# A change to a kernel

A Trainium2 kernel in raw Bass. Each change is traced through the code before it is run; then its result is given, and at the end why.

## The inputs

From the reference program:

~~~python
kernel_name = 'mk_decoder_preln_d1_seqx_r4_4c4cb6'
~~~

The reference program's inputs, by name, type and shape:

~~~text
x: float32 [4, 512, 512]
ctx_2048: float32 [4, 64, 512]
itok_Sx4_0_63: int32 [512, 4]
L0_attn_Wq: float32 [512, 1536]
L0_attn_Wk: float32 [512, 1536]
L0_attn_Wv: float32 [512, 3072]
L0_attn_conv_q: float32 [1536, 4]
L0_attn_conv_k: float32 [1536, 4]
L0_attn_conv_v: float32 [3072, 4]
L0_attn_Wb: float32 [512, 16]
L0_attn_Wa: float32 [512, 16]
L0_attn_A_log: float32 [16]
L0_attn_dt_bias: float32 [16]
L0_attn_Wg: float32 [512, 3072]
L0_attn_norm_weight: float32 [192]
L0_attn_Wo: float32 [3072, 512]
L0_xattn_desc_router: float32 [64, 512]
L0_xattn_W_q: float32 [512, 512]
L0_xattn_b_q: float32 [512]
L0_ffn_gate_w: float32 [2048, 512]
L0_ffn_gate_b: float32 [2048]
L0_ffn_val_w: float32 [2048, 512]
L0_ffn_val_b: float32 [2048]
L0_ffn_out_w: float32 [512, 2048]
L0_ffn_out_b: float32 [512]
~~~

## The kernel

This version passes the check below. Parts that the changes do not touch are left out, as marked.

~~~python
from contextlib import ExitStack
import numpy as np
import concourse.bass as bass
from concourse import mybir
P = 128
F32 = mybir.dt.float32
F16 = mybir.dt.float16
BF16 = mybir.dt.bfloat16
I32 = mybir.dt.int32
U32 = mybir.dt.uint32
ALU = mybir.AluOpType
ACT = mybir.ActivationFunctionType
AXX = mybir.AxisListType.X
ds = bass.ds
B, T, D = 4, 512, 512
H, DK, DV = 16, 96, 192
KC = D // P
NT = B * T // P
CH = T // P
HB = P // 2
# ... lines 21 to 23 left out
FF = 4 * D
# ... lines 25 to 45 left out
C_B = 16
N_BLOCK = B * P // C_B
C_IB = C_ALL
C_HOST = C_IB + C_B * C_B
R_STRIDE = C_B * P + C_B
I_STRIDE = C_B * HB + C_B
def shape_constants():
# ... lines 53 to 59 left out
    c[:, C_IE:C_IE + P] = (r % HB) == (t // C_B % 2 * 2 * C_B + t % C_B)
    for u in range(2):
        c[:, C_MK + u] = (r % HB // C_B == 2 * u + 1)[:, 0]
    c[:, C_MK + 2] = (r % HB >= HB // 2)[:, 0]
    e = np.arange(C_B * C_B)[None, :]
    c[:, C_IB:] = e // C_B == e % C_B
# ... lines 66 to 76 left out
def stage_norm_and_scalars(nc, io, keep):
    x_sb, hhi, hlo, sc, dec, cst, bank, M, cb = (keep[k] for k in ("x", "hhi", "hlo", "sc", "dec", "cst", "bank", "M", "cb"))
    with ExitStack() as ctx:
        def sb(name, shape, dt=F32):
            return ctx.enter_context(nc.sbuf_tensor("n_" + name, shape, dt))
# ... lines 82 to 86 left out
        half = sb("half", [P, NT])
# ... lines 88 to 146 left out
        def _(pool):
            nc.gpsimd.memset(ones[:, :], 1.0).then_inc(g_small, 1)
            nc.gpsimd.memset(half[:, :], -0.5).then_inc(g_small, 1)
# ... lines 150 to 152 left out
            nc.gpsimd.tensor_tensor(rstd[:, :], var[:, :], half[:, :], ALU.pow).then_inc(g_small, 1)
# ... lines 154 to 158 left out
            nc.gpsimd.tensor_tensor(wabl[:, :, :], wab[:, :, :], wabh[:, :, :], ALU.subtract).then_inc(g_small, 1)
# ... lines 160 to 162 left out
        def _(v):
# ... lines 164 to 187 left out
            def four(i):
                for p in range(4):
                    if not isinstance(i, int):
                        v.wait_ge(hT_ready, i * 4 + p - 3)
                    nc.vector.tensor_scalar(hn[p][:, :], x_sb[:, ds(i * 4 + p, 1), :].squeeze(1), mv[:, ds(i * 4 + p, 1), 0],
                                            rstd[:, ds(i * 4 + p, 1)], ALU.subtract, ALU.mult).then_inc(hn_ready, 1)
                for p in range(4):
                    v.wait_ge(hi_ready, i * 4 + p + 1)
                    hs = ds((i * 4 + p) * P, P)
                    nc.vector.scalar_tensor_tensor(out=hlo[:, :, hs], in0=quad[p][:, :].rearrange("p (k t) -> p k t", k=KC),
                                                   scalar=SH, in1=hhi[:, :, hs], op0=ALU.mult, op1=ALU.subtract).then_inc(lo_ready, 1)
# ... lines 199 to 234 left out
        def _(a):
            def four(i):
                for p in range(4):
                    a.wait_ge(hT_ready, i * 4 + p + 1)
                    nc.scalar.activation(hhi[:, :, ds((i * 4 + p) * P, P)], quad[p][:, :].rearrange("p (k t) -> p k t", k=KC),
                                         ACT.Copy, scale=SH).then_inc(hi_ready, 1)
# ... lines 241 to 250 left out
            nc.scalar.activation(M[:, :, :].rearrange("p k n -> p (k n)"), bank[6][:, 0:KC * NSET], ACT.Copy, scale=float(D) ** -0.5).then_inc(M_ready, 1)
# ... lines 252 to 255 left out
        def _(pe):
# ... lines 257 to 268 left out
            for t in range(NT):
                terms = [(x, w, k) for x, w in ((hhi, wabh), (hhi, wabl), (hlo, wabh)) for k in range(KC)]
                for n, (x, w, k) in enumerate(terms):
# ... lines 272 to 310 left out
def stage_delta_rule(nc, io, keep):
    x_sb, hhi, hlo, sc, dec, cst, bank, gam, tern_in, tern_out, smv = (keep[k] for k in ("x", "hhi", "hlo", "sc", "dec", "cst", "bank", "gam", "tern", "tern_out", "smv"))
    with ExitStack() as ctx:
        def sb(name, shape, dt=F32):
            return ctx.enter_context(nc.sbuf_tensor("d_" + name, shape, dt))
        def sem(name):
            return ctx.enter_context(nc.semaphore("d_" + name))
        st = sb("st", [P, KC * DV + 2 * D])
        st_a = st[:, 0:KC * QKV].rearrange("p (k n) -> p k n", k=KC)
        st_g = st[:, 0:KC * DV].rearrange("p (k n) -> p k n", k=KC)
        st_o = st[:, KC * DV:].rearrange("p (i n) -> p i n", i=2)
        wa = [[sb(f"wa{q}{s}", [P, KC, QKV], F16) for s in "hl"] for q in range(2)]
        wg = [sb(f"wg{s}", [P, KC, DV], F16) for s in "hl"]
        wo = [[sb(f"wo{q}{s}", [P, 2, D], F16) for s in "hl"] for q in range(2)]
        nw = sb("nw", [P, 2])
# ... lines 326 to 343 left out
        Gm = sb("Gm", [P, B, P])
        E = sb("E", [P, B, P])
        UB = sb("UB", [P, B, P])
        Em = [sb(f"Em{q}", [P, B, P]) for q in range(2)]
        LT = [sb(f"LT{q}", [P, B, P]) for q in range(2)]
        PT = sb("PT", [P, B, P])
        Lb = sb("Lb", [N_BLOCK, C_B * C_B])
        XTb = sb("XTb", [N_BLOCK, C_B * C_B])
        Xb = sb("Xb", [N_BLOCK, C_B * C_B])
        prod = sb("prod", [N_BLOCK, 2 * C_B * C_B])
# ... lines 354 to 361 stand in the diff
        Dl = sb("Dl", [P, B, DV])
        K2 = sb("K2", [P, B, DK])
        thg = sb("thg", [P, 2 * DV])
        gate = sb("gate", [P, B, DV])
        O = sb("O", [P, B, DV])
        on = sb("on", [P, B, DV])
        junk = sb("junk", [P, B, DV])
        diag = junk[:, :, :].rearrange("p b v -> p (b v)")[:, 0:B * P].rearrange("p (b t) -> p b t", b=B)
        sso = sb("sso", [P, B])
        ms = sb("ms", [P, B])
        rn = sb("rn", [P, B])
        ohl = sb("ohl", [P, B, 3, P], F16)
        onT = sb("onT", [P, 3, B, P], F16)
# ... lines 375 to 381 left out
        ring = nc.dram_tensor("lt_blocks", (N_BLOCK * R_STRIDE,), F32).ap()
        img = [nc.dram_tensor(f"x_blocks{q}", (N_BLOCK * I_STRIDE,), F32).ap() for q in range(2)]
        names = """par_in st_a_in st_g_in st_o_in wa_high wg_high
            const_ready wa_ready wg_ready wo_ready
# ... lines 386 to 388 left out
            ks_done qs_done W_ready qs_read yps_done Y16_ready Y_ready xps_done X_ready x21_done XT_ready
# ... lines 390 to 397 left out
        def hold(eng, sem, value):
            eng.wait_ge(sem, value)
            if not isinstance(value, int):
                eng.sem_inc(held[str(eng.engine)], 1)
        def past(eng, name, value):
            if not isinstance(value, int):
                if eng.engine == nc.vector.engine:
                    eng.wait_ge(s[name], value)
                else:
                    hold(eng, s[name], value)
# ... lines 408 to 410 left out
        def _(sp):
            def load_a(h):
# ... lines 413 to 415 left out
                for name, at, w, lo, n in (("Wq", Q_AT, DK, 0, DK), ("Wv", V_AT, DV, 0, VM), ("Wk", K_AT, DK, 0, DK),
                                           ("Wv", VE_AT, DV, VM, DV - VM)):
                    src = io["L0_attn_" + name].rearrange("(k p) n -> p k n", p=P)
                    sp.dma_start(st_a[:, :, at:at + n], src[:, :, ds(h * w + lo, n)]).then_inc(s["st_a_in"], 16)
            nwt = io["L0_attn_norm_weight"].rearrange("(p one) -> p one", one=1)
            sp.dma_start(nw[:, 0:1], nwt[0:P]).then_inc(s["par_in"], 16)
            for h in range(2):
                sp.dma_start(nw[h * HB:(h + 1) * HB, 1:2], nwt[P:DV]).then_inc(s["par_in"], 16)
# ... lines 424 to 432 left out
            def load_go(k):
                hold(sp, s["wa_ready"], min(k + 2, H) if isinstance(k, int) else k + 2)
                sp.dma_start(st_g, io["L0_attn_Wg"].rearrange("(k p) n -> p k n", p=P)[:, :, ds(k * DV, DV)]).then_inc(s["st_g_in"], 16)
                sp.dma_start(st_o[:, 0, :], io["L0_attn_Wo"][ds(k * DV, P), :]).then_inc(s["st_o_in"], 16)
                for h in range(2):
                    sp.dma_start(st_o[h * HB:(h + 1) * HB, 1, :], io["L0_attn_Wo"][ds(k * DV + P, HB), :]).then_inc(s["st_o_in"], 16)
            rows = ring.rearrange("(b x) -> b x", b=B)[:, 0:P * P].rearrange("b (p e) -> p b e", p=P)
            blocks = ring.rearrange("(q x) -> q x", q=N_BLOCK)[:, 0:C_B * P].rearrange("q (r e) -> q r e", e=P)[:, :, 0:C_B]
# ... lines 441 to 454 left out
            def gather(st):
# ... lines 456 to 458 left out
                sp.dma_start(rows, LT[q][:, :, :]).then_inc(s["L_moved"], 16)
                past(sp, "L_moved", 32 * m + 16)
                past(sp, "rec_done", 13 * m)
                sp.dma_start(Lb[:, :].rearrange("q (r e) -> q r e", e=C_B), blocks).then_inc(s["L_moved"], 16)
            def scatter(st):
                m = st.n + 1
                past(sp, "X_loaded", 64 * m)
                for at, tile, name, value in ((1, XTb, "rec_done", 13 * m + 13), (0, Xb, "Xb_ready", m + 1)):
                    past(sp, name, value)
                    dst = img[at].rearrange("(q x) -> q x", q=N_BLOCK)[:, 0:C_B * HB].rearrange("q (r e) -> q r e", e=HB)[:, :, 0:C_B]
                    sp.dma_start(dst, tile[:, :].rearrange("q (r e) -> q r e", e=C_B)).then_inc(s["X_stored"], 16)
                past(sp, "X_stored", 32 * m + 32)
# ... lines 471 to 477 stand in the diff
                if st.c == 1 and st.recur and st.k + 2 < H:
                    load_a(st.k + 2)
                if st.c == CH - 1 and st.k + 1 < H:
                    load_go(st.k + 1)
                if st.turn:
                    gather(st)
                    for i in done_jobs(st, 0):
                        next_weights(i + 1)
                    scatter(st)
                    for i in done_jobs(st, 1):
                        next_weights(i + 1)
            next_weights(0)
            hold(sp, s["const_ready"], 3)
            for q in range(2):
                sp.dma_start(img[q].rearrange("(p f) -> p f", p=P), XT[:, :, :].rearrange("p b t -> p (b t)")[:, 0:N_BLOCK * I_STRIDE // P]).then_inc(s["block_in"], 16)
            sp.dma_start(XTb[:, :], io["cst"][0:N_BLOCK, C_IB:C_HOST]).then_inc(s["block_in"], 16)
            sp.wait_ge(s["block_in"], 48)
            all_steps(step)
        @block.gpsimd
        def _(pool):
            def prepare():
                nc.gpsimd.memset(mhalf[:, :], -0.5).then_inc(s["const_ready"], 1)
                nc.gpsimd.memset(phalf[:, :], 0.5).then_inc(s["const_ready"], 1)
                nc.gpsimd.memset(XT[:, :, :], 0.0).then_inc(s["const_ready"], 1)
                nc.gpsimd.memset(Y32[:, :, :], 0.0).then_inc(s["const_ready"], 1)
# ... lines 503 to 508 stand in the diff
                nc.gpsimd.memset(nround[:, :], -ROUND).then_inc(s["const_ready"], 1)
            def exponents(n):
                past(pool, "dif_done", n)
                nc.gpsimd.tensor_tensor(Gm[:, :, :], over(U, 1, B),
                                        over(sc[:, G_, ds(n, 1), :].squeeze(1), 2, P), ALU.mult).then_inc(s["Gm_ready"], 1)
            def key_decay(m, q):
                hold(pool, s["Dn_ready"], 5 * m + 5)
                past(pool, "Em_ready", m)
                nc.gpsimd.tensor_tensor(UB[:, :, :], over(cst[:, C_NU:C_NU + P], 1, B), over(Dn[:, :], 2, P), ALU.mult).then_inc(s["kappa_done"], 1)
                nc.gpsimd.tensor_scalar(sse[:, :], nsse[:, :], -1.0, None, ALU.mult).then_inc(s["kappa_done"], 1)
                past(pool, "E_ready", m + 1)
                hold(pool, s["kappa_done"], 4 * m + 2)
# ... lines 521 to 524 left out
            def values(m, q):
                hold(pool, s["kappa_done"], 4 * m + 3)
# ... lines 527 to 531 left out
            def step(st):
# ... lines 533 to 545 left out
                if st.recur:
                    past(pool, "su_done", 2 * n)
                    for i in range(B):
                        nc.gpsimd.tensor_scalar(K2[:, i, :], tok[st.p][:, i, K_AT:K_AT + DK], Em[st.p][:, i, P - 1:P], None,
                                                ALU.mult).then_inc(s["K2_ready"], 1)
                if st.turn:
                    past(pool, "tok_read", B * m + B)
                    past(pool, "ss_done", m)
                    nc.gpsimd.tensor_tensor(sq[:, :, :], tok[st.pm][:, :, Q_AT:Q_AT + DK], tok[st.pm][:, :, Q_AT:Q_AT + DK],
                                            ALU.mult).then_inc(s["sq_done"], 1)
                    values(m, st.pm)
# ... lines 557 to 568 stand in the diff
                if j == 0 and st.cp == 0 and part == 0:
                    past(pe, "wa_ready", st.kp + 1)
                if part == 0:
                    past(pe, "conv_done", 7 * (3 * m + j - 1))
                terms = [(w, x, k) for w, x in ((0, hhi), (1, hhi), (0, hlo)) for k in range(KC)]
                each = len(terms) // parts
                for e in range(part * each, (part + 1) * each):
                    w, x, k = terms[e]
                    last = nc.tensor.matmul(acc[:, :], wa[st.wp][w][:, k, t * P:(t + 1) * P],
                                            x[:, k, :].rearrange("p (b t) -> p b t", b=B)[:, :, st.cp * P:(st.cp + 1) * P],
                                            start=(e == 0), stop=(e == len(terms) - 1))
                if part == parts - 1:
                    last.then_inc(s["proj_done"], 1)
            def to_tokens(st, i):
# ... lines 583 to 586 left out
                if i == 0 and st.n == TERN - 1:
                    past(pe, "fsum_ready", 1)
                    for e, at in enumerate((C_U, C_GT)):
# ... lines 590 to 592 left out
                for t in range(3):
                    src = qT[(st.c + 1) % CH][:, i, :] if t == 0 else yv[st.pm][:, t - 1, i, :]
                    last = nc.tensor.transpose(bank[2][:, t * P:(t + 1) * P], src, ident)
# ... lines 596 to 614 left out
                past(pe, "gate_ready", 2 * n)
                past(pe, "silu_done", 3 * n + 2)
                for i in range(B):
                    last = nc.tensor.matmul(bank[7][:, i * P:(i + 1) * P], key[:, i, :], qT[st.c][0:DK, i, :], start=True, stop=True)
                last.then_inc(s["qk_done"], 1)
            half = (slice(0, HB), slice(HB, P))
            lev = bank[3]
            def even(a):
                return a.rearrange("p (u w e) -> p u w e", w=2, e=C_B)[:, :, 0, :]
            def odd(a):
                return a.rearrange("p (u w e) -> p u w e", w=2, e=C_B)[:, :, 1, :]
# ... lines 626 to 633 stand in the diff
                for i in range(B):
                    for hf in half:
                        nc.tensor.matmul(lev[hf, P + i * 32:P + (i + 1) * 32], XT[hf, i, hf], Y16[hf, i, :, 0, :], start=True, stop=True)
                        last = nc.tensor.matmul(lev[hf, 2 * P + i * 32:2 * P + (i + 1) * 32], Y16[hf, i, :, :, :].rearrange("p u w e -> p (u w e)"),
# ... lines 638 to 647 stand in the diff
                for i in range(B):
                    nc.tensor.matmul(lev[0:HB, i * 32:(i + 1) * 32], XT[0:HB, i, 0:HB], Y32[0:HB, i, 0:32], start=True, stop=True)
                    for h, hf in enumerate(half):
                        last = nc.tensor.matmul(lev[hf, P + i * 32:P + (i + 1) * 32], Y32[hf, i, :], XT[hf, i, h * HB + 32:(h + 1) * HB],
# ... lines 652 to 665 stand in the diff
                if 0 in tiles:
                    if st.c == 0 and pair == 0:
                        pe.wait_ge(s["wg_ready"], st.k + 1)
                    past(pe, "qs_read", B * n + 2 * pair + 2)
                    past(pe, "x_added", B * n - 3 + pair)
                for i in tiles:
                    tile = (2 * pair + i) * CH + st.c
                    terms = [(x, w, k) for x, w in ((hhi, 0), (hhi, 1), (hlo, 0)) for k in range(KC)]
                    for e, (x, w, k) in enumerate(terms):
                        last = nc.tensor.matmul(bank[(4, 7)[pair]][:, i * DV:(i + 1) * DV], x[:, k, tile * P:(tile + 1) * P], wg[w][:, k, :],
                                                start=(e == 0), stop=(e == len(terms) - 1))
                if 1 in tiles:
                    last.then_inc(s["gate_done"], 1)
            def pair_of(st, done, pair, at, lhsT, rhs, rows=P, product=True):
# ... lines 680 to 682 left out
                for i in range(2):
                    e = 2 * pair + i
                    last = nc.tensor.matmul(bank[at][0:rows, i * DV:(i + 1) * DV], lhsT(e), rhs(e), start=True, stop=True)
                last.then_inc(s[done], 1)
            def turn_output(st, part):
                n = st.n
                past(pe, "low_ready", n)
                if part == 0 and st.turn:
                    past(pe, "LT_ready", B * n + 2 * B)
                if part == 1 and st.recur:
                    past(pe, "W_ready", B * n + 4)
                for e, g in enumerate(((0, 1), (2,))[part]):
                    for i in range(B):
                        last = nc.tensor.transpose(bank[6 - part][:, :].bitcast(F16)[:, (e * B + i) * P:(e * B + i + 1) * P],
                                                   ohl[:, i, g, :], idh[:, :])
                last.then_inc(s["onT_done"], 1)
            def output(st, i):
                n = st.n
                if i == 0:
                    past(pe, "onT_ready", 2 * n)
                    past(pe, "wo_ready", st.k + 1 if st.c else st.k)
                if i < 2 and st.recur:
                    past(pe, "qs_read", B * n + 2 * i + 2)
                if i < 2 and not st.recur:
# ... lines 707 to 713 stand in the diff
            def step(st):
                n, c = st.n, st.c
                key, qry = yv[st.p][0:DK, 1, :, :], qT[c]
                def proj(j, part=0, parts=1):
                    if st.project:
                        projection(st, j, part, parts)
                def turn(i):
# ... lines 721 to 730 stand in the diff
                    turn(1)
                    proj(1)
                    turn(2)
                    turn(3)
                    proj(2)
                    if st.output:
                        turn_output(st, 0)
                        turn_output(st, 1)
                        for i in range(B):
                            output(st, i)
# ... lines 741 to 757 stand in the diff
                turn(2)
                x_join(st)
                past(pe, "PT_ready", n + 1)
                pair_of(st, "qs_done", 1, 7, lambda i: qry[0:DK, i, :], lambda i: S[:, i, :], product=c > 0)
                turn(3)
                if st.output:
                    turn_output(st, 0)
                    turn_output(st, 1)
                proj(2)
                if st.output:
                    for i in range(B):
# ... lines 769 to 775 left out
                pair_of(st, "d_done", 0, 6, lambda i: XT[:, i, :], lambda i: V[st.p][:, i, :])
                gates(st, 1, (0,))
                past(pe, "x_added", B * n)
                pair_of(st, "d_done", 1, 5, lambda i: XT[:, i, :], lambda i: V[st.p][:, i, :])
# ... lines 780 to 787 left out
                pair_of(st, "su_done", 0, 4, lambda i: K2[:, i, :], lambda i: Dl[:, i, :], rows=DK, product=c < CH - 1)
                if st.turn:
                    past(pe, "tok_read", B * n + 2 * B)
                pair_of(st, "su_done", 1, 2, lambda i: K2[:, i, :], lambda i: Dl[:, i, :], rows=DK, product=c < CH - 1)
            all_steps(step)
        @block.scalar
        def _(a):
            def tap0(st, j):
# ... lines 796 to 798 left out
                nc.scalar.activation(y[(st.p + j) % 2][:, :, :].rearrange("p b t -> p (b t)"), bank[(st.p + j) % 2][:, :], ACT.Copy,
# ... lines 800 to 805 left out
            def high_a(h, q):
                a.wait_ge(s["st_a_in"], (h + 1) * 64)
                past(a, "proj_done", (h - 1) * 3 * CH)
                nc.scalar.activation(wa[q][0][:, :, :], st_a[:, :, :], ACT.Copy, scale=SW).then_inc(s["wa_high"], 1)
            def high_g(k):
                a.wait_ge(s["st_g_in"], k * 16 + 16)
                past(a, "gate_done", 2 * CH * k)
                nc.scalar.activation(wg[0][:, :, :], st_g[:, :, :], ACT.Copy, scale=SW).then_inc(s["wg_high"], 1)
            def high_o(k, q):
                a.wait_ge(s["st_o_in"], k * 48 + 48)
                past(a, "wo_done", B * CH * (k - 1))
                for i in range(2):
                    nc.scalar.activation(wo[q][0][:, i, :], st_o[:, i, :], ACT.Copy, scale=nw[:, i:i + 1]).then_inc(s["wo_high"], 1)
            def ternary(i):
# ... lines 820 to 825 left out
                nc.scalar.activation(fw[:, :], fw[:, :], ACT.Copy, scale=rgam[:, j // N_C:j // N_C + 1], bias=ROUND).then_inc(s["fw_done"], 1)
# ... lines 827 to 830 left out
            def tokens(st, i):
# ... lines 832 to 834 left out
                    past(a, "V_ready", m - 1)
                    past(a, "K2_ready", B * st.n)
                nc.scalar.activation(tok[st.pm][:, i, :], bank[2][:, 0:QKV], ACT.Copy).then_inc(s["tok_read"], 1)
            def step(st):
                n = st.n
                def decay():
                    past(a, "dif_done", n + 2)
                    past(a, "Em_ready", n + 1)
                    past(a, "LT_ready", B * n + B)
                    nc.scalar.activation(E[:, :, :].rearrange("p b t -> p (b t)"), bank[5][:, :], ACT.Exp).then_inc(s["E_ready"], 1)
# ... lines 845 to 852 stand in the diff
                            last = nc.scalar.activation(XT[hf, :, at:at + C_B],
                                                        lev[hf, 2 * P:3 * P].rearrange("p (b u e) -> p b u e", u=2, e=C_B)[:, :, u, :], ACT.Copy)
                        last.then_inc(s["X_ready"], 1)
                def copy_y32():
                    past(a, "yps_done", 3 * n + 2)
                    nc.scalar.activation(Y32[:, :, 0:32], lev[:, 3 * P:4 * P].rearrange("p (b e) -> p b e", b=B), ACT.Copy,
# ... lines 859 to 872 stand in the diff
                def turn_block():
                    m = n + 1
                    past(a, "rec_done", 13 * m + 13)
                    past(a, "X_stored", 32 * m)
                    nc.scalar.activation(Xb[:, :].rearrange("q (i j) -> q i j", i=C_B), XTb[:, :].rearrange("q (j i) -> q i j", i=C_B),
                                         ACT.Copy).then_inc(s["Xb_ready"], 1)
                def read_qs(pair):
                    past(a, "O_ready", 2 * n)
                    past(a, "qs_done", 2 * n + pair + 1)
                    if st.c == 0:
                        a.sem_inc(s["qs_read"], 2)
                        return
                    for i in (2 * pair, 2 * pair + 1):
                        nc.scalar.activation(Q[:, i, :], bank[(4, 7)[pair]][:, (i % 2) * DV:(i % 2 + 1) * DV], ACT.Copy,
# ... lines 887 to 891 left out
                def read_d(pair):
                    past(a, "d_done", 2 * n + pair + 1)
                    past(a, "su_done", 2 * n)
                    nc.scalar.activation(Dl[:, 2 * pair:2 * pair + 2, :].rearrange("p b v -> p (b v)"), bank[6 - pair][:, 0:2 * DV],
                                         ACT.Copy).then_inc(s["D_ready"], 1)
# ... lines 897 to 904 left out
                def high():
                    past(a, "on_ready", B * n)
                    past(a, "onT_done", 2 * n - 2)
                    nc.scalar.activation(ohl[:, :, :, :].rearrange("p b g t -> p b (g t)")[:, :, 0:DV], on[:, :, :],
                                         ACT.Copy).then_inc(s["high_ready"], 1)
                def read_onT(part):
                    past(a, "onT_done", 2 * n - 1 + part)
                    past(a, "wo_done", B * n - B)
                    w = (2, 1)[part]
                    nc.scalar.activation(onT[:, 2 * part:2 * part + w, :, :].rearrange("p g b t -> p (g b t)"),
                                         bank[6 - part][:, :].bitcast(F16)[:, 0:w * B * P], ACT.Copy).then_inc(s["onT_ready"], 1)
# ... lines 916 to 922 left out
                        high_a(st.k + 2, st.ws)
                    if place == 1 and st.c == CH - 1 and st.k + 1 < H:
                        high_o(st.k + 1, 1 - st.wk)
                P_, T_, R_, O_ = st.project, st.turn, st.recur, st.output
                for go, what in ((T_, decay), (P_, lambda: tap0(st, 0)), (True, lambda: heads(0)), (T_, lambda: jobs(0)), (R_, copy_x32), (T_, lambda: tokens(st, 0)),
                                 (R_, copy_y32), (P_, lambda: tanh(st, 0)), (R_, copy_x64), (T_, lambda: tokens(st, 1)), (O_, high), (P_, lambda: tap0(st, 1)),
                                 (R_, copy_yj), (R_, lambda: read_qs(0)), (T_, lambda: tokens(st, 2)), (R_, join), (R_, lambda: read_qs(1)),
                                 (T_, lambda: tokens(st, 3)), (O_, lambda: read_onT(0)), (O_, lambda: read_onT(1)),
                                 (P_, lambda: tap0(st, 2)), (P_, lambda: tanh(st, 1)), (True, lambda: heads(1)), (T_, lambda: jobs(1)), (R_, lambda: gate_tanh(0)),
                                 (R_, lambda: read_d(0)), (R_, lambda: read_d(1)), (T_, turn_block), (P_, lambda: tanh(st, 2)),
# ... lines 933 to 939 stand in the diff
        def _(v):
            def low_a(h, q):
                v.wait_ge(s["wa_high"], h + 1)
                nc.vector.scalar_tensor_tensor(out=wa[q][1][:, :, :], in0=st_a[:, :, :], scalar=SW, in1=wa[q][0][:, :, :],
                                               op0=ALU.mult, op1=ALU.subtract).then_inc(s["wa_ready"], 1)
            def low_g(k):
                v.wait_ge(s["wg_high"], k + 1)
                nc.vector.scalar_tensor_tensor(out=wg[1][:, :, :], in0=st_g[:, :, :], scalar=SW, in1=wg[0][:, :, :],
# ... lines 948 to 956 stand in the diff
                if tap == 1:
                    v.wait_ge(s["tap0_done"], q + 1)
                else:
                    v.wait_ge(s["conv_done"], 7 * q + tap - 1)
                yy, pp = y[(st.p + j) % 2], bank[(st.p + j) % 2][:, :].rearrange("p (b t) -> p b t", b=B)
                nc.vector.scalar_tensor_tensor(out=yy[:, :, tap:], in0=pp[:, :, 0:P - tap], scalar=cw[:, ds(st.kp, 1), t, 3 - tap],
                                               in1=yy[:, :, tap:], op0=ALU.mult, op1=ALU.add).then_inc(s["conv_done"], 1)
                if tap < 3:
                    return
                if st.cp:
# ... lines 967 to 987 left out
            def step(st):
                n, m, c = st.n, st.n + 1, st.c
                def y16():
                    v.wait_ge(s["yps_done"], 3 * n + 1)
                    for u in range(2):
                        here = slice(u * C_B, (u + 1) * C_B)
# ... lines 994 to 1017 left out
                def square(tile, w, row, col):
                    t = tile[:, :]
                    return bass.AP(tensor=t.tensor, offset=t.offset + row * C_B + col, ap=[list(t.ap[0]), [2 * w * (C_B + 1), C_B // (2 * w)], [C_B, w], [1, w]])
                def recursion(i):
# ... lines 1022 to 1027 left out
                    elif i < 5:
                        corner, a, b = square(XTb, 2, 0, 2), square(XTb, 2, 0, 0)[:, :, 0, 1:2], square(XTb, 2, 2, 2)[:, :, 0, :]
                        M = square(Lb, 2, 0, 2)
                        t = part[:, 0:C_B // 2].rearrange("q (g i) -> q g i", i=2)
# ... lines 1032 to 1039 left out
                    else:
                        w, kind = 4 << ((i - 5) // 4), (i - 5) % 4
                        g = C_B // (2 * w)
                        prods, parts = prod[:, 0:g * w * w * w], part[:, 0:g * w * w]
# ... lines 1044 to 1067 left out
                def out_pair(pair):
# ... lines 1069 to 1071 left out
                    two = slice(2 * pair, 2 * pair + 2)
# ... lines 1073 to 1077 left out
                def masked():
# ... lines 1079 to 1081 left out
                    for i in range(B):
                        nc.vector.scalar_tensor_tensor(out=LT[st.pm][:, i, :], in0=bank[6][:, i * P:(i + 1) * P], scalar=Dn[:, i:i + 1],
# ... lines 1084 to 1112 left out
                def low():
# ... lines 1114 to 1116 left out
                    nc.vector.tensor_tensor(ohl[:, :, 2, :], on[:, :, 0:P], ohl[:, :, 0, :], ALU.subtract)
                    nc.vector.tensor_tensor(flat[:, :, DV:2 * P], on[:, :, P:DV], flat[:, :, P:DV], ALU.subtract).then_inc(s["low_ready"], 1)
# ... lines 1119 to 1144 left out
                        low_o(st.k, st.wk)
                    if place == 1 and c == CH - 2 and st.k + 2 < H:
                        low_a(st.k + 2, st.ws)
                for go, what in ((T_, keyscale), (T_, masked), (R_, y16), (P_, lambda: conv(st, 0, 1)), (P_, lambda: conv(st, 0, 2)), (R_, products), (P_, lambda: conv(st, 0, 3)),
                                 (R_, lambda: w_pair(0)), (R_, lambda: w_pair(1)), (n == TERN - 1, magnitudes), (True, lambda: lows(0)), (P_, lambda: silu(st, 0)), (O_, gated), rec(0), rec(1),
                                 rec(2), rec(3), (O_, low), (P_, lambda: conv(st, 1, 1)), (P_, lambda: conv(st, 1, 2)), rec(4),
                                 (P_, lambda: conv(st, 1, 3)), rec(5), (T_, norms), rec(6), (True, lambda: lows(1)), (P_, lambda: silu(st, 1)), rec(7),
                                 (O_, lambda: add_x(0)), rec(8), (O_, lambda: add_x(1)), rec(9), (P_, lambda: conv(st, 2, 1)), rec(10),
                                 (O_, lambda: add_x(2)), rec(11), (O_, lambda: add_x(3)), (n >= NS - 2, token_stats), rec(12), (P_, lambda: conv(st, 2, 2)),
                                 (R_, lambda: gate_pair(0)), (P_, lambda: conv(st, 2, 3)), (P_, lambda: silu(st, 2)),
                                 (R_, lambda: out_pair(0)), (R_, lambda: out_pair(1)), (R_, state), (R_, lambda: gate_pair(1))):
# ... lines 1156 to 1162 stand in the diff
def stage_sets(nc, io, keep):
    x_sb, cst, bank, ffn_mv, M, cb, smv, gam = (keep[k] for k in ("x", "cst", "bank", "ffn_mv", "M", "cb", "smv", "gam"))
    with ExitStack() as ctx:
        def sb(name, shape, dt=F32):
            return ctx.enter_context(nc.sbuf_tensor("s_" + name, shape, dt))
        def sem(name):
            return ctx.enter_context(nc.semaphore("s_" + name))
        ctxs = sb("ctxs", [NSET, B, D])
        stats = sb("stats", [P, B, 6])
        var = sb("var", [P, CH, B])
        half = sb("half", [P, B])
# ... lines 1174 to 1192 left out
        rows = nc.dram_tensor("gate_rows", (3, FF), BF16).ap()
# ... lines 1194 to 1200 left out
        def _(sp):
# ... lines 1202 to 1206 left out
            for w, dst in enumerate((keep["wgT"][:, :, :].rearrange("p k (f d) -> p (k f) d", d=D),
# ... lines 1208 to 1210 left out
            sp.dma_start(rows.rearrange("r (p j) -> p r j", p=P), gpart[:, :, :]).then_inc(s["rows_out"], 16)
            sp.wait_ge(s["rows_out"], 16)
            for lo, n in ((0, 3), (3, 2), (5, 1)):
                sp.dma_start(keep["grow"][lo:lo + n, :], rows[0:n, :]).then_inc(keep["ffn_in"], 16)
        @block.gpsimd
        def _(pool):
            nc.gpsimd.memset(half[:, :], -0.5).then_inc(s["half_ready"], 1)
# ... lines 1218 to 1221 left out
            for c in range(CH):
                pool.wait_ge(s["var_ready"], c + 1)
                nc.gpsimd.tensor_tensor(rstd[:, c, :], var[:, c, :], half[:, :], ALU.pow).then_inc(s["rstd_ready"], 1)
# ... lines 1225 to 1274 left out
        def _(a):
            def copies(c):
                for i in range(B):
# ... lines 1278 to 1280 left out
                    nc.scalar.activation(xT[c % 2 * B + i][:, :, :].rearrange("p k t -> p (k t)"), bank[i][:, :], ACT.Copy).then_inc(s["xT_ready"], 1)
# ... lines 1282 to 1284 left out
            def weights(c):
# ... lines 1286 to 1288 left out
                nc.scalar.activation(wT[c % 2][:, :, :].rearrange("n b t -> n (b t)"), bank[4 + c][0:NSET, :], ACT.Copy).then_inc(s["wT_ready"], 1)
# ... lines 1290 to 1299 left out
        def _(v):
            def select(c):
# ... lines 1302 to 1310 left out
                nc.vector.tensor_tensor(gap[:, c, :], top[:, c, :, 1], top[:, c, :, 0], ALU.subtract).then_inc(s["gap_ready"], 1)
# ... lines 1312 to 1354 left out
            nc.vector.tensor_tensor(gres[:, :], gs[:, :], gpart[:, 0, :], ALU.subtract).then_inc(s["part_done"], 1)
# ... lines 1356 to 1358 left out
            nc.vector.tensor_tensor(gpart[:, 2, :], gres[:, :], gpart[:, 1, :], ALU.subtract).then_inc(s["part_done"], 1)
# ... lines 1360 to 1367 left out
def stage_ffn(nc, io, keep):
# ... lines 1369 to 1371 left out
    with ExitStack() as ctx:
        def sb(name, shape, dt=F32):
            return ctx.enter_context(nc.sbuf_tensor("f_" + name, shape, dt))
# ... lines 1375 to 1378 left out
        half = sb("half", [P, NT])
# ... lines 1380 to 1413 left out
        def _(pool):
            nc.gpsimd.memset(half[:, :], -0.5).then_inc(s["gsmall"], 1)
            nc.gpsimd.tensor_scalar(var[:, :], mv[:, :, 1], LN_EPS, None, ALU.add).then_inc(s["gsmall"], 1)
            pool.wait_ge(s["gsmall"], 2)
            nc.gpsimd.tensor_tensor(rstd[:, :], var[:, :], half[:, :], ALU.pow).then_inc(s["gsmall"], 1)
            nc.gpsimd.tensor_copy(idb[:, :], cst[:, C_ID:C_ID + P]).then_inc(s["gsmall"], 1)
            def split(t):
# ... lines 1421 to 1425 left out
                nc.gpsimd.tensor_tensor(s2[:, :], scale.broadcast_to([P, 2]), s6[:, 0:2], ALU.subtract).then_inc(s["split_link"], 1)
# ... lines 1427 to 1429 left out
                nc.gpsimd.tensor_tensor(s6[:, 5:6], s2[:, 0:1], s6[:, 3:4], ALU.subtract).then_inc(s["split_link"], 1)
            def product(t, f):
                fsl = slice(f * 512, (f + 1) * 512)
# ... lines 1433 to 1447 left out
        def _(a):
            def round_h(t):
                a.wait_ge(s["hn_ready"], t + 1)
                past(a, s["hq_ready"], t)
                nc.scalar.activation(hr[:, :], hn[:, :], ACT.Copy, scale=g4[t % 2][:, 2:3], bias=ROUND).then_inc(s["hr_ready"], 1)
            def turned_h(t):
# ... lines 1454 to 1456 left out
                nc.scalar.activation(hqT[t % 2][:, :, :].rearrange("p k t -> p (k t)"), turned[:, 0:D], ACT.Copy).then_inc(s["hT_ready"], 1)
                nc.scalar.activation(s6T[t % 2][:, :], turned[0:6, D:D + P], ACT.Copy).then_inc(s["hT_ready"], 1)
            def silu(t, f):
                fsl = slice(f * 512, (f + 1) * 512)
# ... lines 1461 to 1465 left out
            def round_a(t, h):
                hsl = slice(h * HF, (h + 1) * HF)
                a.wait_ge(s["scale_ready"], t + 1)
                nc.scalar.activation(zg[t % 2][:, hsl], zv[t % 2][:, hsl], ACT.Copy, scale=a4[:, 2:3], bias=ROUND).then_inc(s["round_ready"], 1)
            def turned_a(t, h):
                a.wait_ge(s["aqT_done"], 2 * t + h + 1)
                past(a, s["out_done"], t)
                nc.scalar.activation(aqT[:, h * 8:(h + 1) * 8, :].rearrange("p k t -> p (k t)"), bank[(6, 4)[h]][:, :].bitcast(BF16),
                                     ACT.Copy).then_inc(s["aqT_ready"], 1)
# ... lines 1475 to 1499 left out
        def _(pe):
# ... lines 1501 to 1509 left out
            def hidden(t, f):
                if f == 0:
                    pe.wait_ge(s["hT_ready"], 2 * t + 2)
                fsl = slice(f * 512, (f + 1) * 512)
# ... lines 1514 to 1553 left out
        def _(v):
            def norm(t):
# ... lines 1556 to 1561 left out
                link(nc.vector.tensor_scalar(hn[:, :], x_sb[:, t, :], mv[:, t, 0:1], rstd[:, t:t + 1], ALU.subtract, ALU.mult), 1)
# ... lines 1563 to 1570 left out
            def quantize(t):
                v.wait_ge(s["hr_ready"], t + 1)
                past(v, s["hT_done"], t)
                nc.vector.tensor_scalar(hq[:, :], hr[:, :], ROUND, 127.0, ALU.subtract, ALU.min).then_inc(s["hq_ready"], 1)
            def value(t, f):
                fsl = slice(f * 512, (f + 1) * 512)
# ... lines 1577 to 1598 left out
            def quantize_a(t, h):
                hsl = slice(h * HF, (h + 1) * HF)
                v.wait_ge(s["round_ready"], 2 * t + h + 1)
                past(v, s["aqT_done"], 2 * t - 1 + h)
                nc.vector.tensor_scalar(aq[:, hsl], zg[t % 2][:, hsl], ROUND, 127.0, ALU.subtract, ALU.min).then_inc(s["aq_ready"], 1)
# ... lines 1604 to 1660 left out
        for name, shape, dt in (("wgT", [P, KC, FF], BF16), ("wvT", [P, KC, FF], BF16), ("woT", [P, N_C, D], BF16),
                                ("grow", [6, FF], BF16), ("vb", [P, FF], F32), ("ob", [P, D], F32)):
            keep[name] = ctx.enter_context(nc.sbuf_tensor(name, shape, dt))
        keep["ffn_mv"] = ctx.enter_context(nc.sbuf_tensor("ffn_mv", [P, NT, 2], F32))
        stage_sets(nc, io, keep)
        stage_ffn(nc, io, keep)
_INS = ["x", "ctx_2048", "itok_Sx4_0_63", "L0_attn_Wq", "L0_attn_Wk", "L0_attn_Wv", "L0_attn_conv_q", "L0_attn_conv_k",
        "L0_attn_conv_v", "L0_attn_Wb", "L0_attn_Wa", "L0_attn_A_log", "L0_attn_dt_bias", "L0_attn_Wg", "L0_attn_norm_weight",
        "L0_attn_Wo", "L0_xattn_W_q", "L0_xattn_b_q", "L0_ffn_gate_b", "L0_ffn_val_b", "L0_ffn_out_b"]
def kernel(**inputs):
    import numpy as _np
# ... lines 1672 to 1678 stand in the diff
        arrays[f"in_{name}_dram"] = a
        io[name] = nc.dram_tensor(f"in_{name}_dram", a.shape, _mybir.dt.from_np(a.dtype), kind="ExternalInput").ap()
    for name in ("gate_w", "val_w", "out_w"):
        a = _np.ascontiguousarray(_np.asarray(inputs[f"L0_ffn_{name}"]).T)
        arrays[f"turned_{name}"] = a
        io[name + "T"] = nc.dram_tensor(f"turned_{name}", a.shape, _mybir.dt.from_np(a.dtype), kind="ExternalInput").ap()
    a = _np.ascontiguousarray(_np.asarray(inputs["L0_xattn_desc_router"]).T)
    arrays["turned_router"] = a
    io["routerT"] = nc.dram_tensor("turned_router", a.shape, _mybir.dt.from_np(a.dtype), kind="ExternalInput").ap()
    arrays["shape_constants"] = shape_constants()
    io["cst"] = nc.dram_tensor("shape_constants", arrays["shape_constants"].shape, _mybir.dt.float32, kind="ExternalInput").ap()
    io["out"] = nc.dram_tensor("out_0_dram", (B, T, D), _mybir.dt.float32, kind="ExternalOutput").ap()
# ... lines 1691 to 1693 left out
~~~

## The check

Each version is built for the chip and then run in the instruction-level simulator with its race detector on. The run must end, and the outputs must be finite and agree with the reference within bounds. A version can fail by a data race, a semaphore race, a deadlock, NaN or inf, wrong values, a read of memory that it has not written, or a refusal by the build. The simulator fills memory that was never written with NaN and refuses most reads of bytes that still belong to an earlier tile.

## Change 1, to the kernel above

~~~diff
--- before.py
+++ after.py
@@ -354,8 +354,8 @@
         part = sb("part", [N_BLOCK, C_B * C_B // 4])
         Y16 = sb("Y16", [P, B, 2, 2, C_B])
         Y32 = sb("Y32", [P, B, HB])
-        YJ = sb("YJ", [P, B, HB])
-        X = sb("X", [P, B, HB])
+        YJ = sb("YJ", [P, B + 1, HB])
+        X = sb("X", [P, 2, B, HB])
         XT = sb("XT", [P, B, P])
         S = sb("S", [DK, B, DV])
         Q = sb("Q", [P, B, DV])
@@ -471,7 +471,7 @@
                 past(sp, "d_done", 2 * m)
                 for h in range(2):
                     hf, at = slice(h * HB, (h + 1) * HB), h * (HB // C_B) * I_STRIDE
-                    for tile, src in ((XT[hf, :, hf], img[1]), (X[hf, :, :], img[0])):
+                    for tile, src in ((XT[hf, :, hf], img[1]), (X[hf, h, :, :], img[0])):
                         src = src.rearrange("(b x) -> b x", b=B)[:, at:at + HB * HB].rearrange("b (p e) -> p b e", p=HB)
                         sp.dma_start(tile, src).then_inc(s["X_loaded"], 16)
             def step(st):
@@ -503,6 +503,11 @@
                 nc.gpsimd.tensor_tensor(Y16[:, :, :, :, :].rearrange("p b u w e -> p b (u w e)"), over(ident[:, 0:HB], 1, B),
                                         over(ident[:, HB:P], 1, B), ALU.add).then_inc(s["const_ready"], 1)
                 nc.gpsimd.tensor_copy(idh[:, :], ident).then_inc(s["const_ready"], 1)
+                nc.gpsimd.memset(YJ[:, :, :], 0.0).then_inc(s["const_ready"], 1)
+                hold(pool, s["const_ready"], 7)
+                for e, tile in enumerate((X[HB:P, 0, :, :], wo[0][1][HB:P, 1, :], wo[1][1][HB:P, 1, :])):
+                    nc.gpsimd.memset(tile, 0.0).then_inc(s["const_ready"], 1)
+                    hold(pool, s["const_ready"], 8 + e)
                 hold(pool, s["par_in"], 16 * 8)
                 nc.gpsimd.tensor_scalar(cw[:, :, :, :], cw[:, :, :, :], 0.5 / SHW, None, ALU.mult).then_inc(s["const_ready"], 1)
                 nc.gpsimd.tensor_scalar(nw[:, :], nw[:, :], SW, None, ALU.mult).then_inc(s["const_ready"], 1)
@@ -557,12 +562,11 @@
                     past(pool, "ss_done", m + 1)
                     nc.gpsimd.tensor_scalar(epsq[st.pm][:, :], ss[:, :], EPS, EPS * DK * NORM, ALU.add, ALU.mult).then_inc(s["kappa_done"], 1)
             prepare()
-            hold(pool, s["const_ready"], 6)
-            hold(pool, s["const_ready"], 9)
+            hold(pool, s["const_ready"], 13)
             all_steps(step)
         @block.tensor
         def _(pe):
-            pe.wait_ge(s["const_ready"], 6)
+            pe.wait_ge(s["const_ready"], 10)
             def projection(st, j, part, parts):
                 m, t = st.n + 2, ORDER[j]
                 acc = bank[(st.p + j) % 2]
@@ -626,8 +630,8 @@
             def y_16(st):
                 hold(pe, s["X_loaded"], 64 * st.n + 64)
                 for i in range(B):
-                    for hf in half:
-                        last = nc.tensor.matmul(lev[hf, i * 32:(i + 1) * 32], LT[st.p][hf, i, hf], even(X[hf, i, :]), start=True, stop=True)
+                    for h, hf in enumerate(half):
+                        last = nc.tensor.matmul(lev[hf, i * 32:(i + 1) * 32], LT[st.p][hf, i, hf], even(X[hf, h, i, :]), start=True, stop=True)
                 last.then_inc(s["yps_done"], 1)
             def x_16(st):
                 hold(pe, s["Y16_ready"], st.n + 1)
@@ -638,10 +642,10 @@
                                                 odd(XT[hf, i, hf]), start=True, stop=True)
                 last.then_inc(s["xps_done"], 1)
             def y_32(st):
-                hold(pe, s["X_ready"], 6 * st.n + 3)
+                hold(pe, s["X_ready"], 7 * st.n + 4)
                 for i in range(B):
-                    for hf in half:
-                        last = nc.tensor.matmul(lev[hf, 3 * P + i * 32:3 * P + (i + 1) * 32], LT[st.p][hf, i, hf], X[hf, i, 0:32], start=True, stop=True)
+                    for h, hf in enumerate(half):
+                        last = nc.tensor.matmul(lev[hf, 3 * P + i * 32:3 * P + (i + 1) * 32], LT[st.p][hf, i, hf], X[hf, h, i, 0:32], start=True, stop=True)
                 last.then_inc(s["yps_done"], 1)
             def x_32(st):
                 hold(pe, s["Y_ready"], 2 * st.n + 1)
@@ -652,14 +656,15 @@
                                                 start=True, stop=True)
                 last.then_inc(s["xps_done"], 1)
             def y_join(st):
-                hold(pe, s["X_ready"], 6 * st.n + 6)
+                hold(pe, s["X_ready"], 7 * st.n + 7)
                 for i in range(B):
-                    last = nc.tensor.matmul(lev[HB:P, 2 * P + i * HB:2 * P + (i + 1) * HB], LT[st.p][0:HB, i, HB:P], X[0:HB, i, :], start=True, stop=True)
+                    last = nc.tensor.matmul(lev[:, 2 * P + i * HB:2 * P + (i + 1) * HB], LT[st.p][:, i, :], X[:, 0, i, :], start=True, stop=True)
                 last.then_inc(s["yps_done"], 1)
             def x_join(st):
                 hold(pe, s["Y_ready"], 2 * st.n + 2)
                 for i in range(B):
-                    last = nc.tensor.matmul(lev[0:HB, 2 * P + i * HB:2 * P + (i + 1) * HB], YJ[HB:P, i, :], XT[HB:P, i, HB:P], start=True, stop=True)
+                    last = nc.tensor.matmul(lev[:, 2 * P + i * HB:2 * P + (i + 1) * HB], YJ[:, i:i + 2, :].rearrange("p b t -> p (b t)"),
+                                            XT[:, i, HB:P], start=True, stop=True)
                 last.then_inc(s["x21_done"], 1)
             def gates(st, pair, tiles=(0, 1)):
                 n = st.n
@@ -707,7 +712,7 @@
                     past(pe, "gate_ready", 2 * n - 1 + i)
                 wh, wl = wo[st.wn]
                 terms = [(onT[:, 0, i, :], wh[:, 0, :]), (onT[:, 0, i, :], wl[:, 0, :]), (onT[:, 2, i, :], wh[:, 0, :]),
-                         (onT[:, 1, i, :], wh[:, 1, :]), (onT[0:HB, 1, i, :], wl[0:HB, 1, :])]
+                         (onT[:, 1, i, :], wh[:, 1, :]), (onT[:, 1, i, :], wl[:, 1, :])]
                 for e, (o, w) in enumerate(terms):
                     last = nc.tensor.matmul(bank[(4, 7, 6, 5)[i]][:, :], o, w, start=(e == 0), stop=(e == len(terms) - 1))
                 last.then_inc(s["wo_done"], 1)
@@ -721,10 +726,13 @@
                     if st.turn:
                         to_tokens(st, i)
                 proj(0, 0, 3)
+                if c == 0:
+                    proj(0, 1, 3)
                 if st.turn:
                     keys(st)
                     exponent_sums(st)
-                proj(0, 1, 3)
+                if c:
+                    proj(0, 1, 3)
                 proj(0, 2, 3)
                 if not st.recur:
                     turn(0)
@@ -741,17 +749,19 @@
                     return
                 y_16(st)
                 queries(st)
+                proj(1, 0, 6)
                 x_16(st)
                 pair_of(st, "ks_done", 0, 4, lambda i: key[:, i, :], lambda i: S[:, i, :], product=c > 0)
                 past(pe, *(("E_ready", n + 2) if st.turn else ("O_ready", 2 * n)))
                 pair_of(st, "ks_done", 1, 5, lambda i: key[:, i, :], lambda i: S[:, i, :], product=c > 0)
                 turn(0)
                 y_32(st)
-                proj(1, 0, 3)
+                proj(1, 1, 6)
+                proj(1, 2, 6)
                 x_32(st)
                 turn(1)
-                proj(1, 1, 3)
-                proj(1, 2, 3)
+                for part in (3, 4, 5):
+                    proj(1, part, 6)
                 y_join(st)
                 past(pe, "W_ready", B * n + 2)
                 pair_of(st, "qs_done", 0, 4, lambda i: qry[0:DK, i, :], lambda i: S[:, i, :], product=c > 0)
@@ -845,8 +855,9 @@
                 lev, halves = bank[3], (slice(0, HB), slice(HB, P))
                 def copy_x32():
                     past(a, "xps_done", 2 * n + 1)
-                    nc.scalar.activation(X[:, :, :].rearrange("p b (u w e) -> p (b u) w e", w=2, e=C_B)[:, :, 0, :],
-                                         lev[:, P:2 * P].rearrange("p (u e) -> p u e", e=C_B), ACT.Copy).then_inc(s["X_ready"], 1)
+                    for h, hf in enumerate(halves):
+                        nc.scalar.activation(X[hf, h, :, :].rearrange("p b (u w e) -> p (b u) w e", w=2, e=C_B)[:, :, 0, :],
+                                             lev[hf, P:2 * P].rearrange("p (u e) -> p u e", e=C_B), ACT.Copy).then_inc(s["X_ready"], 1)
                     for h, hf in enumerate(halves):
                         for u in range(2):
                             at = h * HB + u * 32 + C_B
@@ -859,14 +870,14 @@
                                          scale=cst[:, C_MK + 2:C_MK + 3]).then_inc(s["Y_ready"], 1)
                 def copy_x64():
                     past(a, "xps_done", 2 * n + 2)
-                    nc.scalar.activation(X[32:HB, :, 0:32], lev[32:HB, 0:P].rearrange("p (b e) -> p b e", b=B), ACT.Copy).then_inc(s["X_ready"], 1)
+                    nc.scalar.activation(X[32:HB, 0, :, 0:32], lev[32:HB, 0:P].rearrange("p (b e) -> p b e", b=B), ACT.Copy).then_inc(s["X_ready"], 1)
                     for h in range(2):
                         r = slice(h * HB, h * HB + 32)
                         nc.scalar.activation(XT[r, :, h * HB + 32:(h + 1) * HB], lev[r, P:2 * P].rearrange("p (b e) -> p b e", b=B),
                                              ACT.Copy).then_inc(s["X_ready"], 1)
                 def copy_yj():
                     past(a, "yps_done", 3 * n + 3)
-                    nc.scalar.activation(YJ[HB:P, :, :].rearrange("p b t -> p (b t)"), lev[HB:P, 2 * P:], ACT.Copy).then_inc(s["Y_ready"], 1)
+                    nc.scalar.activation(YJ[HB:P, 0:B, :].rearrange("p b t -> p (b t)"), lev[HB:P, 2 * P:], ACT.Copy).then_inc(s["Y_ready"], 1)
                 def join():
                     past(a, "x21_done", n + 1)
                     nc.scalar.activation(XT[0:HB, :, HB:P], lev[0:HB, 2 * P:].rearrange("p (b t) -> p b t", b=B), ACT.Copy).then_inc(s["XT_ready"], 1)
@@ -933,7 +944,7 @@
                                  (R_, lambda: gate_tanh(1)), (R_, squares)):
                     if go:
                         what()
-            a.wait_ge(s["const_ready"], 9)
+            a.wait_ge(s["const_ready"], 13)
             high_a(0, 0)
             all_steps(step)
         @block.vector
@@ -948,9 +959,9 @@
                                                op0=ALU.mult, op1=ALU.subtract).then_inc(s["wg_ready"], 1)
             def low_o(k, q):
                 v.wait_ge(s["wo_high"], 2 * k + 2)
-                for i in range(2):
-                    last = nc.vector.scalar_tensor_tensor(out=wo[q][1][:, i, :], in0=st_o[:, i, :], scalar=nw[:, i:i + 1], in1=wo[q][0][:, i, :],
-                                                          op0=ALU.mult, op1=ALU.subtract)
+                for i, rows in enumerate((slice(0, P), slice(0, HB))):
+                    last = nc.vector.scalar_tensor_tensor(out=wo[q][1][rows, i, :], in0=st_o[rows, i, :], scalar=nw[rows, i:i + 1],
+                                                          in1=wo[q][0][rows, i, :], op0=ALU.mult, op1=ALU.subtract)
                 last.then_inc(s["wo_ready"], 1)
             def conv(st, j, tap):
                 q, t = 3 * (st.n + 2) + j, ORDER[j]
@@ -1156,7 +1167,7 @@
                     if go:
                         what()
             nc.vector.memset(S[:, :, :], 0.0).then_inc(s["S_ready"], B)
-            v.wait_ge(s["const_ready"], 8)
+            v.wait_ge(s["const_ready"], 12)
             low_a(0, 0)
             v.wait_ge(s["block_in"], 48)
             all_steps(step)
@@ -1672,7 +1683,7 @@
     import concourse.bacc as _bacc
     from concourse import mybir as _mybir
     from concourse.bass_utils import run_bass_kernel_spmd as _run
-    nc = _bacc.Bacc("TRN2", target_bir_lowering=False, num_devices=1)
+    nc = _bacc.Bacc("TRN2", target_bir_lowering=False, num_devices=1, dynamic_dma_scratch_size=2048)
     arrays, io = {}, {}
     for name in _INS:
         a = _np.ascontiguousarray(inputs[name])
~~~

### Trace

1. The hunks, in order.
- `YJ` grows to `[P, B + 1, HB]` and `X` to `[P, 2, B, HB]` (SBUF).
- Scatter loads `X[hf, h, :, :]`; semaphore `X_loaded`.
- `prepare()` gains four Pool memsets (`YJ`, `X[HB:P, 0]`, the upper half of `wo[q][1][:, 1]`) on `const_ready`, with holds at 7, 8, 9 and 10.
- `const_ready` waits move: Pool 9 to 13, PE 6 to 10, ACT 9 to 13, DVE 8 to 12.
- `y_16` and `y_32` index `X[hf, h, i]`; the `X_ready` waits become `7n+4` and `7n+7`.
- `y_join` and `x_join` become full 128-row, 128-column matmuls into bank 3.
- The last output term takes `wl` over all 128 rows.
- `proj(0, 1, 3)` moves before `keys` when `c == 0`; `proj(1)` is cut in six, with part 0 before `x_16`.
- `copy_x32` becomes two X copies; `copy_x64` and `copy_yj` are re-indexed.
- `low_o` writes only rows 0:64 of `wo[q][1][:, 1]`.
- `dynamic_dma_scratch_size=2048` is passed to the builder.

2. `const_ready` count. Pool order is mhalf 1, phalf 2, XT 3, Y32 4, Y16 5, idh 6, YJ 7, X 8, wo[0] 9, wo[1] 10, cw 11, nw 12, nround 13. The old order gave cw 7, nw 8, nround 9, which matches the old waits. `hold(pool, s["const_ready"], 8 + e)` gives 8, 9, 10 after the respective memset, so each is satisfiable. PE at 10 covers every zeroed tile. DVE at 12 covers `nw` for `low_o`. ACT at 13 covers `nw` as a scale in `high_o`, and `YJ` before `copy_yj`. SP's `hold(sp, s["const_ready"], 3)` still means XT. The new holds carry ints, so `held` is not incremented and per-step hold counts do not move.

3. `X_ready` count. In `copy_x32` the new loop increments once per `h`: 2. The second loop's `last.then_inc` stands inside the `h` loop: 2 more, so 4. `copy_x64` adds 1 for X and 2 for XT: 3. A step adds 7. At n=0 `y_32` waits 4 and `y_join` 7; at n=1, 11 and 14; at n=15, 109 and 112. All match. Any `X_ready` waiter in the omitted lines cannot be examined.

4. Who writes X before it is read? `X[0:64, 0]` and `X[64:128, 1]` come from scatter, `X[hf, h, :, :]`, a 64 by 4 by 64 destination matching `src` as `p b e`. `y_16` holds `X_loaded` at `64n+64`, four DMAs of 16. `X[64:128, 0]` comes from the Pool memset, and no later line writes it: `copy_x32` writes `X[hf, h]`, and `copy_x64` writes `X[32:HB, 0]`. `X[0:64, 1]` stays unwritten; is it read? `y_16` and `y_32` take `X[hf, h, ...]`, and `y_join` takes `X[:, 0, i, :]`, so no. The load of the next block overwrites X after `past(sp, "d_done", 2 * m)`; `d_done` is issued on PE after that step's `y_join`, and matmuls complete in program order by the Trainium skill's TensorE page.

5. `copy_x32` shapes. `X[hf, h, :, :]` is 64 by 4 by 64; b has stride 64 and u stride 32, so `(b u)` merges to 8 groups with 16 elements. The source `lev[hf, P:2 * P]` is 64 by 8 by 16. They agree. Start partitions are 0 and 64, and the writes are fp32 to SBUF.

6. `y_join` values. Output row m is the sum over k of `LT[k, i, m] * X[k, 0, i, n]`. For k of 64 and more X is zero, so rows 64..127 equal the old product, if `LT[64:128]` is finite. `masked` writes `LT[st.pm][:, i, :]` on all partitions from bank 6, and scatter's partner already moves the entire tile through `rows`. The decay is `ACT.Exp` of bank 5, and its lower-left part arises by the same formula as the diagonal-block parts that `y_32` already multiplies. The omitted tail of `masked` cannot be read, but nothing printed makes it infinite. Rows 0..63 get a finite by-product that `copy_yj` does not read.

7. Does that by-product overwrite something live in bank 3? `lev[0:64, 2P:4P]` is read by `copy_x32` (2P:3P) and `copy_y32` (3P:4P). `y_join` holds `X_ready` at `7n+7`, raised by `copy_x64`, which follows both on ACT's FIFO; PE has also held `Y_ready` at `2n+1` in `x_32` and `X_ready` at `7n+4` in `y_32`. The reads are finished. ACT's next touch of the bank is `copy_yj`, after `yps_done` `3n+3`. No PE write meets an ACT read in bank 3.

8. `x_join`. `YJ[:, i:i+2, :]` flattens contiguously to 128 columns; for i=3 it takes slots 3 and 4, and slot 4 holds memset zeros. Output rows 0..63 use `YJ[:, i]`. Rows 0..63 of `YJ` stay zero, since `copy_yj` writes `YJ[HB:P, 0:B]`. The new operand rows `XT[0:64, i, 64:128]` are memset zeros at n=0 and the previous join's finite values later, so their term is zero. Is the read ordered against that previous join? Printed order puts the `d_done` products on whole `XT[:, i, :]` after it within the preceding step, and they already require the join's result; PE passes them before the next step. The join of this step waits `x21_done` `n+1`, so it cannot overwrite the operand early.

9. The extra output rows 64..127 of `x_join` overwrite what `copy_yj` reads. `hold(pe, s["Y_ready"], 2 * st.n + 2)` counts `copy_y32` and `copy_yj`, so the read has finished. `join` reads rows 0..63 afterwards, and no printed reader wants rows 64..127.

10. PSUM bits. Every bank 3 matmul in this stage is a one-instruction group with `start=True`; the skill's PSUM page says that clears bits, not data, so the wider zero region damages no open accumulation. The projection group stays open across more instructions, but those go to banks 2 to 7, while its bank is 0 or 1.

11. Projection parts. There are 12 terms; with six parts each does 2: 0-1, 2-3, 4-5, then 6-11 by the loop `(3, 4, 5)`. Part 5 increments `proj_done` once and `start` falls at e=0. `proj(0)` runs 0, 1, 2 in both branches on `c`. Could the earlier part 0 deadlock? It waits `conv_done` at `7 * 3m`, meaning all convolutions through the preceding step's j=2. DVE runs those before `out_pair` and `state` of that preceding step, and they need nothing from PE's step n. This closes by the list order in DVE's `step`.

12. Output term. Rows 64..127 of `onT[:, 1, i, :]` are already read by the preceding `wh[:, 1, :]` term, hence written and finite. `wl[64:128, 1]` is Pool's zero for both q, and `low_o` now writes `slice(0, HB)` only, so the zeros persist. The sum is unchanged. In `low_o` all operands start at partition 0 with 64 rows, and `wo_ready` still rises once, after both operations on one engine.

13. Space. YJ grows by 256 bytes and X by 1024, 1280 per partition. The named scratch is cut to 2048 from the 16 KiB the skill gives, freeing more than that. The skill ties that scratch to SWDGE descriptors; every printed DMA is issued by `sp`, an HWDGE queue. Omitted Pool lines cannot be checked.

14. Weighing. Counts, initialisation and bank ordering all close. The riskiest new access is `x_join` writing bank 3 on partitions 64..127, where `copy_yj` reads; `hold(pe, s["Y_ready"], 2 * st.n + 2)` closes it. The residue is finite `LT` in the newly multiplied quadrant and the smaller scratch. The forecast is a pass.

Verdict before the run: it passes the check (chance of passing: 86 in 100).

### Result

The version passed the check. It also gave the right result on a Trainium2 chip.

## Why change 1 passed

A near version failed with a data race:

~~~text
RaceCondition: Serialization hazard (Pool instruction with Q7 core 4 writing SBUF partitions 64-79 then Pool instruction with Q7 core 0 writing SBUF partitions 64-79): the earlier instruction is Pool instruction #19 and engine Pool is only synchronized with Pool instructions through #13 when the current instruction issues; two Q7 cores both reading, or both writing, the same 16 SBUF partitions at the same time can corrupt data and hang the Pool engine (seen on trn2 hardware). Make the Pool engine wait for the earlier instruction's completion before it issues the current one.
Earlier instruction:
[cut]
~~~

From that version to this one:

~~~diff
--- before.py
+++ after.py
@@ -504,8 +504,9 @@
                                         over(ident[:, HB:P], 1, B), ALU.add).then_inc(s["const_ready"], 1)
                 nc.gpsimd.tensor_copy(idh[:, :], ident).then_inc(s["const_ready"], 1)
-                nc.gpsimd.memset(X[HB:P, 0, :, :], 0.0).then_inc(s["const_ready"], 1)
                 nc.gpsimd.memset(YJ[:, :, :], 0.0).then_inc(s["const_ready"], 1)
-                for q in range(2):
-                    nc.gpsimd.memset(wo[q][1][HB:P, 1, :], 0.0).then_inc(s["const_ready"], 1)
+                hold(pool, s["const_ready"], 7)
+                for e, tile in enumerate((X[HB:P, 0, :, :], wo[0][1][HB:P, 1, :], wo[1][1][HB:P, 1, :])):
+                    nc.gpsimd.memset(tile, 0.0).then_inc(s["const_ready"], 1)
+                    hold(pool, s["const_ready"], 8 + e)
                 hold(pool, s["par_in"], 16 * 8)
                 nc.gpsimd.tensor_scalar(cw[:, :, :, :], cw[:, :, :, :], 0.5 / SHW, None, ALU.mult).then_inc(s["const_ready"], 1)
@@ -642,5 +643,5 @@
                 last.then_inc(s["xps_done"], 1)
             def y_32(st):
-                hold(pe, s["X_ready"], 7 * st.n + 2)
+                hold(pe, s["X_ready"], 7 * st.n + 4)
                 for i in range(B):
                     for h, hf in enumerate(half):
@@ -648,5 +649,4 @@
                 last.then_inc(s["yps_done"], 1)
             def x_32(st):
-                hold(pe, s["X_ready"], 7 * st.n + 4)
                 hold(pe, s["Y_ready"], 2 * st.n + 1)
                 for i in range(B):
~~~

The place most easily broken is `prepare()`, where Pool writes at two different start partitions. `YJ[:, :, :]` starts at partition 0, so its core 4 writes partitions 64-79. `X[HB:P, 0, :, :]` starts at partition 64, and a Pool instruction's cores are counted from its start partition, so there core 0 writes 64-79. The buffers differ; the shared partitions are the hazard, and Pool program order does not make one instruction wait for another.

The near version put `memset(X[HB:P, 0, :, :], 0.0)` directly after the full-height `idh` copy, and the two `wo` memsets after the full-height `YJ` memset, with no Pool wait among them. Its message names exactly core 4 then core 0 on 64-79, Pool being synchronized only through #13, and so not through the earlier instruction, #19, when the later one issued. The pair is cut off; likely it is the `idh` copy and the `X` memset.

In the passing version `hold(pool, s["const_ready"], 7)` needs all seven earlier increments before the first half-height memset. `hold(pool, s["const_ready"], 8 + e)` then separates the three memsets and, at 10, finishes the last before the full-height `cw` instruction. The deciding rule comes from the message. The GPSIMD skill page supports the premise that consecutive Pool instructions are no barrier between cores.

The trace in hindsight. The forecast was right, but no step met the real risk. Step 2 counted `const_ready` correctly yet treated the new holds only as "satisfiable", never asking what they order on Pool. Step 12 is false in "all operands start at partition 0 with 64 rows": `low_o` uses `slice(0, P)`, 128 rows, for i=0 and 64 only for i=1. The recounts hold: 13 increments, 7 `X_ready` per step, 12 terms in six parts, 1280 bytes. Step 8 rested on an unprinted wait for the join's result, step 6 on the omitted part of `masked`, and step 13 on unseen Pool lines. The pass settles, for the simulated inputs, the finite values and the smaller scratch; the chip result was right too.

To carry over. When added Pool instructions start at a different partition from their neighbours, map each one's cores from its own start partition, and check that a completion wait separates neighbours whose different cores share 16 partitions, even if the buffers differ.
